# Node-table write-out on the ScalarE queue: regrouped chunk pairs, interleaved with the hidden-layer activations

A Trainium2 kernel in raw Bass, reviewed for correctness before it was run.

## The reference

~~~python
import numpy as np
import jax
import jax.numpy as jnp
def _softmax(x, axis=-1):
    return jax.nn.softmax(x, axis=axis)
def _gelu(x):
    return jax.nn.gelu(x, approximate=True)
def _silu(x):
    return jax.nn.silu(x)
def _sigmoid(x):
    return jax.nn.sigmoid(x)
def _layernorm(x, axis=-1, eps=1e-05):
    m = jnp.mean(x, axis=axis, keepdims=True)
    v = jnp.var(x, axis=axis, keepdims=True)
    return (x - m) / jnp.sqrt(v + eps)
def _scatter_add(tgt, idx, src, axis=0):
    return tgt.at[idx].add(src)
def _segment_sum(src, seg, n):
    return jax.ops.segment_sum(src, seg, n)
kernel_name = 'mk_gnn_resnorm_d2_gnn_r32_878d0b'
def setup_inputs(seed: int=0):
    np.random.seed(seed)
    _w = jnp.asarray
    def _rec_inputs():
        import jax
        import jax.numpy as jnp
        _gk = jax.random.key(seed)
        x = -0.000202 + 1 * jax.random.normal(jax.random.fold_in(_gk, 1), (3125, 64), jnp.float32)
        _s = jax.random.randint(jax.random.fold_in(_gk, 2), (50000,), 0, 3125, jnp.int32)
        _d = jax.random.randint(jax.random.fold_in(_gk, 3), (50000,), 0, 3125, jnp.int32)
        _loop = jnp.arange(3125, dtype=jnp.int32)
        src = jnp.concatenate([_s, _d, _loop])
        dst = jnp.concatenate([_d, _s, _loop])
        _o = jnp.argsort(dst, stable=True)
        src = src[_o]
        dst = dst[_o]
        edge_attr_32 = -8.62073e-06 + 0.999901 * jax.random.normal(jax.random.fold_in(_gk, 12), (103125, 32), jnp.float32)
        return (x, src, dst, edge_attr_32)
    x, src, dst, edge_attr_32 = _rec_inputs()
    def _L0_gnn_setup():
        import jax, jax.numpy as jnp
        import numpy as np
        N_NODES = 3125
        N_EDGES = 31250
        NODE_DIM = 64
        EDGE_DIM = 32
        EPS = 1e-05
        SLOPE = 0.1
        def _mlp2(v, W1, b1, W2, b2):
            h = jax.nn.leaky_relu(v @ W1 + b1, negative_slope=SLOPE)
            return h @ W2 + b2
        key = jax.random.key(seed)
        ks = jax.random.split(key, 8)
        s = 0.05
        return {'x': jax.random.normal(ks[0], (N_NODES, NODE_DIM), dtype=jnp.float32), 'edge_attr': jax.random.normal(ks[1], (N_EDGES, EDGE_DIM), dtype=jnp.float32), 'W1n': jax.random.normal(ks[2], (NODE_DIM, 2 * NODE_DIM), dtype=jnp.float32) * s, 'b1n': jnp.zeros((2 * NODE_DIM,), dtype=jnp.float32), 'W2n': jax.random.normal(ks[3], (2 * NODE_DIM, NODE_DIM), dtype=jnp.float32) * s, 'b2n': jnp.zeros((NODE_DIM,), dtype=jnp.float32), 'W1e': jax.random.normal(ks[4], (EDGE_DIM, NODE_DIM), dtype=jnp.float32) * s, 'b1e': jnp.zeros((NODE_DIM,), dtype=jnp.float32), 'W2e': jax.random.normal(ks[5], (NODE_DIM, NODE_DIM), dtype=jnp.float32) * s, 'b2e': jnp.zeros((NODE_DIM,), dtype=jnp.float32), 'res_w': jnp.ones((1,), dtype=jnp.float32), 'dp_scale': jnp.ones((1,), dtype=jnp.float32), 'gamma': jnp.ones((NODE_DIM,), dtype=jnp.float32), 'beta': jnp.zeros((NODE_DIM,), dtype=jnp.float32), 'edge_index': jax.random.randint(ks[6], (2, N_EDGES), 0, N_NODES, dtype=jnp.int64) if jax.config.jax_enable_x64 else jax.random.randint(ks[6], (2, N_EDGES), 0, N_NODES, dtype=jnp.int32)}
    _L0_gnn_all = _L0_gnn_setup()
    _L0_gnn_in = {k: v for k, v in _L0_gnn_all.items() if k in ('W1n', 'b1n', 'W2n', 'b2n', 'W1e', 'b1e', 'W2e', 'b2e', 'res_w', 'dp_scale', 'gamma', 'beta')}
    del _L0_gnn_all
    def _L1_gnn_setup():
        import jax, jax.numpy as jnp
        import numpy as np
        N_NODES = 3125
        N_EDGES = 1250000
        IN_FEAT = 64
        OUT_FEAT = 64
        key = jax.random.key(seed)
        k_h, k_w, k_b, k_s, k_d = jax.random.split(key, 5)
        h = jax.random.normal(k_h, (N_NODES, IN_FEAT), dtype=jnp.float32)
        W = jax.random.normal(k_w, (OUT_FEAT, 2 * IN_FEAT), dtype=jnp.float32) * 0.05
        b = jax.random.normal(k_b, (OUT_FEAT,), dtype=jnp.float32) * 0.05
        src = jax.random.randint(k_s, (N_EDGES,), 0, N_NODES, dtype=jnp.int64)
        dst = jax.random.randint(k_d, (N_EDGES,), 0, N_NODES, dtype=jnp.int64)
        return {'h': h, 'W': W, 'b': b, 'src': src, 'dst': dst}
    _L1_gnn_all = _L1_gnn_setup()
    _L1_gnn_in = {k: v for k, v in _L1_gnn_all.items() if k in ('W', 'b')}
    del _L1_gnn_all
    return {'x': x, 'src': src, 'dst': dst, 'edge_attr_32': edge_attr_32, 'L0_gnn_W1n': _L0_gnn_in['W1n'], 'L0_gnn_b1n': _L0_gnn_in['b1n'], 'L0_gnn_W2n': _L0_gnn_in['W2n'], 'L0_gnn_b2n': _L0_gnn_in['b2n'], 'L0_gnn_W1e': _L0_gnn_in['W1e'], 'L0_gnn_b1e': _L0_gnn_in['b1e'], 'L0_gnn_W2e': _L0_gnn_in['W2e'], 'L0_gnn_b2e': _L0_gnn_in['b2e'], 'L0_gnn_res_w': _L0_gnn_in['res_w'], 'L0_gnn_dp_scale': _L0_gnn_in['dp_scale'], 'L0_gnn_gamma': _L0_gnn_in['gamma'], 'L0_gnn_beta': _L0_gnn_in['beta'], 'L1_gnn_W': _L1_gnn_in['W'], 'L1_gnn_b': _L1_gnn_in['b']}
def reference(x, src, dst, edge_attr_32, L0_gnn_W1n, L0_gnn_b1n, L0_gnn_W2n, L0_gnn_b2n, L0_gnn_W1e, L0_gnn_b1e, L0_gnn_W2e, L0_gnn_b2e, L0_gnn_res_w, L0_gnn_dp_scale, L0_gnn_gamma, L0_gnn_beta, L1_gnn_W, L1_gnn_b):
    import jax
    import jax.numpy as jnp
    def _L0_gnn_ref(x, edge_attr, W1n, b1n, W2n, b2n, W1e, b1e, W2e, b2e, res_w, dp_scale, gamma, beta, edge_index):
        import jax, jax.numpy as jnp
        import numpy as np
        N_NODES = 3125
        N_EDGES = 31250
        NODE_DIM = 64
        EDGE_DIM = 32
        EPS = 1e-05
        SLOPE = 0.1
        def _mlp2(v, W1, b1, W2, b2):
            h = jax.nn.leaky_relu(v @ W1 + b1, negative_slope=SLOPE)
            return h @ W2 + b2
        num_nodes = x.shape[0]
        x_t = _mlp2(x, W1n, b1n, W2n, b2n)
        e_t = _mlp2(edge_attr, W1e, b1e, W2e, b2e)
        src, dst = (edge_index[0], edge_index[1])
        msgs = x_t[src] * e_t * dp_scale
        aggregated = jax.ops.segment_sum(msgs, dst, num_segments=num_nodes)
        out = x + aggregated * res_w
        mu = jnp.mean(out, axis=-1, keepdims=True)
        var = jnp.mean(jnp.square(out - mu), axis=-1, keepdims=True)
        return (out - mu) * jax.lax.rsqrt(var + EPS) * gamma + beta
    def _L1_gnn_ref(h, W, b, src, dst):
        import jax, jax.numpy as jnp
        import numpy as np
        N_NODES = 3125
        N_EDGES = 1250000
        IN_FEAT = 64
        OUT_FEAT = 64
        n = h.shape[0]
        msum = jax.ops.segment_sum(h[src], dst, num_segments=n)
        deg = jax.ops.segment_sum(jnp.ones(src.shape, h.dtype), dst, num_segments=n)
        h_N = msum / jnp.maximum(deg, 1.0)[:, None]
        h_total = jnp.concatenate([h, h_N], axis=1)
        return h_total @ W.T + b
    edge_index = jnp.stack([src, dst])
    x = _layernorm(x + _L0_gnn_ref(x, edge_attr_32, L0_gnn_W1n, L0_gnn_b1n, L0_gnn_W2n, L0_gnn_b2n, L0_gnn_W1e, L0_gnn_b1e, L0_gnn_W2e, L0_gnn_b2e, L0_gnn_res_w, L0_gnn_dp_scale, L0_gnn_gamma, L0_gnn_beta, edge_index), axis=-1)
    x = _layernorm(x + _L1_gnn_ref(x, L1_gnn_W, L1_gnn_b, src, dst), axis=-1)
    return x
_drawn_inputs = setup_inputs
def setup_inputs(seed=0):
    import zlib
    import numpy as np
    out = dict(_drawn_inputs(seed))
    spreads = {'L0_gnn_b1n': (0.0, 0.1),
     'L0_gnn_b2n': (0.0, 0.1),
     'L0_gnn_b1e': (0.0, 0.1),
     'L0_gnn_b2e': (0.0, 0.1),
     'L0_gnn_gamma': (1.0, 0.2),
     'L0_gnn_beta': (0.0, 0.1)}
    factors = {}
    for name, (base, spread) in spreads.items():
        noise = np.random.default_rng([zlib.crc32(name.encode()), seed]).standard_normal(out[name].shape)
        drawn = base * np.exp(spread * noise) if base else spread * noise
        out[name] = jnp.asarray(drawn.astype(out[name].dtype))
    for name, factor in factors.items():
        out[name] = (out[name] * factor).astype(out[name].dtype)
    return out
~~~

## The kernel before

This version passed the check below.

Parts that the change does not touch are left out, as marked.

~~~python
from contextlib import ExitStack
import concourse.bass as bass
from concourse import mybir
F32 = mybir.dt.float32
F16 = mybir.dt.float16
BF16 = mybir.dt.bfloat16
U32 = mybir.dt.uint32
I32 = mybir.dt.int32
ALU = mybir.AluOpType
ACT = mybir.ActivationFunctionType
AX_X = mybir.AxisListType.X
P = 128
EPS = 1e-5
SLOPE = 0.1
TILES = 4
GROUP = TILES * P
SLOTS = 2
RING = 4
SPAN = 20
WARM = 6
TABLE_PARTS = 4
WINDOW = 448
PAD_DST = 1 << 14
MAX_COUNT = 256
PARTS = 3
def up(n, m):
    return -(-n // m)
def wait_from(eng, sem, count):
    if not isinstance(count, int) or count > 0:
        eng.wait_ge(sem, count)
def gnn_kernel(nc, n_edges, x_nat, x_t, src_cols, dst_rows, dst_cols, ea_t, W1n, b1n, W2n, b2n, W1e, b1e, W2e, b2e,
               res_w, dp_scale, gamma, beta, W1_t, b1, out):
    N, D = out.shape
    H = W1n.shape[1]
    FE = W1e.shape[0]
    HE = W1e.shape[1]
    BLKS = up(N, P)
    NP = BLKS * P
    GROUPS = src_cols.shape[1] // TILES
    ITERS = GROUPS // SLOTS
    LAST = up(n_edges, P) - (GROUPS - 1) * TILES
    LOOPS = GROUPS // RING - 1
    NWIN = up(N, WINDOW)
    MC = D + 1
    KEYS = BLKS * SPAN
    CB = 4
    CH = up(BLKS, CB)
    CHUNKS = [(CB * c, min(CB, BLKS - CB * c)) for c in range(CH)]
    BATCH = 5
    NBATCH = BLKS // BATCH
    PIECES = [(BATCH * n, BATCH) for n in range(NBATCH - 1)] + [(BLKS - BATCH, BATCH - 1), (BLKS - 1, 1)]
    LO, KEY, REL = range(3)
    FIRST_NODES = (CH + 1) // 2 * CB * P
    assert 0 < LAST <= TILES and NBATCH * BATCH == BLKS and KEYS <= 512 and NWIN * WINDOW <= NP
    with ExitStack() as ctx:
        def sem(name):
            return ctx.enter_context(nc.semaphore(name))
        def alloc(scope):
            return lambda name, shape, dt=F32: scope.enter_context(nc.sbuf_tensor(name, shape, dt))
        xt_table = nc.dram_tensor("xt_table", [NP, D], F32, kind="Internal")
        hw_table = nc.dram_tensor("hw_table", [NP, D], F32, kind="Internal")
        base_dram = nc.dram_tensor("base_dram", [1, GROUPS], F32, kind="Internal")
        span_dram = nc.dram_tensor("span_dram", [1, GROUPS], F32, kind="Internal")
        sb = alloc(ctx)
        w1e_bd = sb("w1e_bd", [P, 2, P])
        w2e_bd = sb("w2e_bd", [P, P])
        b2e_rows = sb("b2e_rows", [PARTS, TILES, D], BF16)
        ones_row = sb("ones_row", [PARTS, P], BF16)
        ones_col = sb("ones_col", [P, 1])
        b1e_sb = sb("b1e_sb", [P, 1])
        b1e_up = sb("b1e_up", [P, 1])
        b1e_lo = sb("b1e_lo", [P, 1])
        b2n_bc = sb("b2n_bc", [P, D])
        gam_bc = sb("gam_bc", [P, D])
        bet_bc = sb("bet_bc", [P, D])
        b1_bc = sb("b1_bc", [P, D])
        rw_bc = sb("rw_bc", [P, 2])
        scl = sb("scl", [P, 1])
        wab = sb("wab", [D, 2, D])
        ident = sb("ident", [P, P])
        eps_sb = sb("eps_sb", [P, 1])
        iota_k = sb("iota_k", [P, 512], F16)
        iota_s = sb("iota_s", [P, SPAN])
        flags = sb("flags", [P, 2], I32)
        zero_col = sb("zero_col", [P, 1])
        unused = sb("unused", [P, 1])
        aggT = sb("aggT", [MC, NP])
        early = ExitStack()
        eb = alloc(early)
        xT = eb("xT", [D, NP])
        hidT = eb("hidT", [H, NP])
        xt_sb = eb("xt_sb", [P, BLKS, D])
        rows_i = eb("rows_i", [ITERS, SLOTS, GROUP], I32)
        rows_f = eb("rows_f", [ITERS, SLOTS, GROUP])
        w1n_sb = eb("w1n_sb", [D, H])
        w2n_sb = eb("w2n_sb", [H, D])
        b1n_sb = eb("b1n_sb", [H, 1])
        b1n_lo = eb("b1n_lo", [H, 1])
        dst_i = eb("dst_i", [P, GROUPS * TILES], I32)
        low = eb("low", [ITERS, SLOTS])
        high = eb("high", [ITERS, SLOTS])
        base_bc = eb("base_bc", [P, GROUPS])
        span_bc = eb("span_bc", [P, GROUPS])
        widest = eb("widest", [P, 1])
        b2e_sb = eb("b2e_sb", [PARTS, TILES, D])
        b2e_hi = eb("b2e_hi", [PARTS, TILES, D], BF16)
        b2e_mid = eb("b2e_mid", [PARTS, TILES, D], BF16)
        b2e_lo = eb("b2e_lo", [PARTS, TILES, D], BF16)
        hi_i = eb("hi_i", [P, GROUPS * TILES], I32)
        lo_i = eb("lo_i", [P, GROUPS * TILES], I32)
        g_src = eb("g_src", [P, GROUPS * TILES], I32)
        g_dst = eb("g_dst", [P, GROUPS * TILES])
        g_dst_i = eb("g_dst_i", [P, GROUPS * TILES], I32)
        g_iota = eb("g_iota", [P, WINDOW])
        g_key = eb("g_key", [P, SLOTS, TILES])
        g_rel = eb("g_rel", [P, 2, TILES])
        g_oh = eb("g_oh", [P, 2, TILES, WINDOW])
        g_idx = eb("g_idx", [P, RING, TILES], I32)
        g_xg = eb("g_xg", [P, RING, TILES, D])
        g_msg = eb("g_msg", [P, SLOTS, TILES, MC])
        early.close()
        A = sb("A", [P, BLKS, NP], BF16)
        EARLY_BLKS = 9
        ACT_BLKS = 2
        MLP_BLKS = 2 * NP * 4 // (NP * 2)
        ROW_BLKS = (2 * NP * 4 + BLKS * D * 4 + 2 * SLOTS * GROUP * 4) // (NP * 2)
        assert 4 * (2 * NP + BLKS * D + 2 * SLOTS * GROUP + 3 * GROUPS * TILES + 2 * GROUPS + H + D + 10 * D + 16) <= EARLY_BLKS * NP * 2
        loop = ExitStack()
        lb = alloc(loop)
        src_sb = lb("src_sb", [P, GROUPS * TILES], I32)
        keys = lb("keys", [P, GROUPS * 3 * TILES], F16)
        base_i = lb("base_i", [1, GROUPS], I32)
        idx = lb("idx", [P, RING, TILES], I32)
        keyf = lb("keyf", [P, SLOTS, 3 * TILES])
        ea = lb("ea", [P, RING, P])
        hT = lb("hT", [P, SLOTS, 2, 2, P])
        xg = lb("xg", [P, RING, TILES, D])
        msg = lb("msg", [P, SLOTS, TILES, MC])
        oh_lo = lb("oh_lo", [P, SLOTS, TILES, P], BF16)
        oh_key = lb("oh_key", [P, SLOTS, TILES, KEYS], BF16)
        oh_rel = lb("oh_rel", [P, SLOTS, TILES, SPAN])
        loop.close()
        tb = alloc(ctx)
        x_sb = tb("x_sb", [P, BLKS, D])
        x1_sb = tb("x1_sb", [P, BLKS, D])
        parts = tb("parts", [P, BLKS, PARTS, D], BF16)
        sq = tb("sq", [P, 2, BATCH, D])
        res = tb("res", [P, BATCH, D])
        x1T = tb("x1T", [D, BATCH, P])
        stat = tb("stat", [P, 2, 4, BATCH])
        rdeg = tb("rdeg", [P, BLKS])
        heavy = tb("heavy", [P, BLKS])
        n_heavy = tb("n_heavy", [1, 1])
        X_FIRST = BATCH * (GROUPS * TILES // (BATCH * D))
        ps = ctx.enter_context(nc.psum_tensor("ps", [P, 8, 512], F32))
        ps_h = [ps[:, j, 0:2 * P] for j in range(SLOTS)]
        ps_e = [ps[:, 2 + j, 0:TILES * D] for j in range(SLOTS)]
        ps_a = [ps[:, 4 + j, 0:KEYS] for j in range(SLOTS)]
        ps_s = [ps[0:MC, 6 + j, 0:SPAN] for j in range(SLOTS)]
        ps_w = [ps[0:MC, 4 + j, 0:WINDOW] for j in range(2)]
        ps_t = [ps[:, 6 + j, :] for j in range(2)]
        EARLY_PAIRS = 4
        NEAR_BANKS = (0, 1, 6, 7, 2, 3, 4, 5)
# ... lines 164 to 177 left out
        node_mm = sem("node_mm")
        node_sum = sem("node_sum")
        table_written = sem("table_written")
        span_found = sem("span_found")
        span_written = sem("span_written")
# ... lines 183 to 245 left out
        def row(ap, nb=BATCH):
            return ap.rearrange("p (a d) -> p a d", a=1).to_broadcast([P, nb, D])
        def a_words(b0, b1):
            return A[:, b0:b1, :].rearrange("p b n -> p (b n)").bitcast(U32)
        CONSTS = 16 * 9
        REST = 16 * 7
# ... lines 252 to 261 left out
        def tiles_of(g):
            return LAST if isinstance(g, int) and g == GROUPS - 1 else TILES
        def row_of(v, n):
            return v.rearrange("(a d) -> a d", a=1).to_broadcast([P, n])
        def natural(table):
            return table[:, :].rearrange("(b p) d -> p b d", p=P)
        def lin_of():
# ... lines 269 to 274 left out
        def blocks_of(pair):
            return range(2 * pair, min(2 * pair + 2, BLKS))
        def x1_of(n):
            return x1_sb[:, n * BATCH:(n + 1) * BATCH, :] if 0 <= n < NBATCH else None
        def back_of(n):
            return ps_t[n % 2][:, 0:BATCH * MC].rearrange("p (b c) -> p b c", c=MC)
        @block.sync
        def _(sp):
# ... lines 283 to 286 left out
            sp.dma_start(b2n_bc[:, :], row_of(b2n, D)).then_inc(second_loaded, 16)
            sp.dma_start(xT[:, FIRST_NODES:NP], x_t[:, FIRST_NODES:NP]).then_inc(second_loaded, 16)
            sp.dma_start(src_sb[:, :], src_cols).then_inc(src_loaded, 16)
            sp.dma_start(dst_i[:, :], dst_cols).then_inc(dst_loaded, 16)
# ... lines 291 to 299 left out
            sp.wait_ge(span_found, 2)
            sp.dma_start(base_dram[:, :].rearrange("a (i j) -> (a i) j", j=SLOTS), low[:, :]).then_inc(span_written, 16)
            sp.dma_start(span_dram[:, :].rearrange("a (i j) -> (a i) j", j=SLOTS), high[:, :]).then_inc(span_written, 16)
            sp.wait_ge(span_written, 32)
            sp.dma_start(base_bc[:, :], base_dram[:, :].to_broadcast([P, GROUPS])).then_inc(span_back, 16)
            sp.dma_start(span_bc[:, :], span_dram[:, :].to_broadcast([P, GROUPS])).then_inc(span_back, 16)
            sp.dma_start(gam_bc[:, :], row_of(gamma, D)).then_inc(rest_loaded, 16)
            sp.dma_start(bet_bc[:, :], row_of(beta, D)).then_inc(rest_loaded, 16)
            sp.dma_start(b1_bc[:, :], row_of(b1, D)).then_inc(rest_loaded, 16)
            sp.dma_start(rw_bc[:, 0:1], row_of(res_w, 1)).then_inc(rest_loaded, 16)
            sp.dma_start(rw_bc[:, 1:2], row_of(dp_scale, 1)).then_inc(rest_loaded, 16)
            for half in range(2):
                sp.dma_start(wab[:, half, :], W1_t[half * D:(half + 1) * D, :]).then_inc(rest_loaded, 16)
            def load_ahead(g, j, turn):
                if exists(g + RING):
                    sp.wait_ge(h_done, g + 1)
                    sp.dma_start(ea[:, j, :], ea_t[:, bass.ds((g + RING) * P, P)]).then_inc(ea_landed[j], 16)
            steps(sp, load_ahead)
            sp.wait_ge(idx_ready, GROUPS)
            sp.dma_start(x_sb[:, 0:X_FIRST, :], x_nat[0:X_FIRST * P, :].rearrange("(b p) d -> p b d", p=P)).then_inc(x_first_back, 16)
            sp.wait_ge(sums_done, 1)
            sp.dma_start(x_sb[:, X_FIRST:BLKS, :], x_nat[X_FIRST * P:NP, :].rearrange("(b p) d -> p b d", p=P)).then_inc(x_back, 16)
            for n, (b0, nb) in enumerate(PIECES):
                sp.wait_ge(out_ready, n + 1)
                whole = min(nb, N // P - b0)
                if whole:
                    sp.dma_start(out[b0 * P:(b0 + whole) * P, :].rearrange("(b p) d -> p b d", p=P),
                                 x_sb[:, b0:b0 + whole, :]).then_inc(out_written, 16)
                if whole < nb:
                    full = (b0 + whole) * P
                    sp.dma_start(out[full:N, :], x_sb[0:N - full, b0 + whole, :]).then_inc(out_written, 16)
            sp.wait_ge(out_written, 16 * len(PIECES))
        def gather_group(table, index, rows, landed, g, j):
            for k in range(tiles_of(g)):
                nc.gpsimd.indirect_dma_start(
                    out=rows[:, j, k, :], out_offset=None, in_=table[:, :],
                    in_offset=bass.IndirectOffsetOnAxis(ap=index[:, j, k:k + 1], axis=0)).then_inc(landed[j], 16)
        @block.gpsimd
        def _(pool):
            links = [0]
            def pool_link(ins):
                links[0] += 1
                ins.then_inc(pool_chain, 1)
                pool.wait_ge(pool_chain, links[0])
            nc.gpsimd.iota(iota_k[:, :], pattern=[[1, 512]], base=0, channel_multiplier=0,
                           allow_small_or_imprecise_dtypes=True).then_inc(iotas, 1)
            nc.gpsimd.iota(iota_s[:, :], pattern=[[1, SPAN]], base=0, channel_multiplier=0,
                           allow_small_or_imprecise_dtypes=True).then_inc(iotas, 1)
            nc.gpsimd.memset(ident[:, :], 0.0).then_inc(idents, 1)
            pool.wait_ge(idents, 1)
            nc.gpsimd.affine_select(out=ident[:, :], in_=ident[:, :], compare_op=ALU.not_equal, fill=1.0,
                                    base=0, pattern=[[-1, P]], channel_multiplier=1).then_inc(idents, 1)
            nc.gpsimd.memset(a_words(EARLY_BLKS, BLKS - ACT_BLKS), 0).then_inc(a_zero, 1)
            pool.wait_ge(table_written, 16 * TABLE_PARTS)
            def gather(g, j, turn):
                pool.wait_ge(idx_ready, g + 1)
                wait_from(pool, msgs_done, g - RING + 1)
                pool.sem_inc(slot_turns, 1)
                gather_group(xt_table, idx, xg, gathered, g, j)
            steps(pool, gather)
            pool.wait_ge(rest_loaded, REST)
            for n in range(NBATCH + 2):
                if n < NBATCH:
                    y = x1_of(n)
                    pool.wait_ge(normed, n + 1)
                    pool_link(nc.gpsimd.tensor_tensor(y, y, row(gam_bc[:, :]), ALU.mult))
                    pool_link(nc.gpsimd.tensor_tensor(y, y, row(bet_bc[:, :]), ALU.add))
                    nc.gpsimd.tensor_tensor(y, y, x_sb[:, n * BATCH:(n + 1) * BATCH, :], ALU.add).then_inc(rows_mixed, 1)
                if n >= 2:
                    y = x1_of(n - 2)
                    pool.wait_ge(root_added, n - 1)
                    nc.gpsimd.tensor_tensor(y, y, row(b1_bc[:, :]), ALU.add).then_inc(bias_added, 1)
            pool.wait_ge(flag_made, 2)
            fast = nc.gpsimd.value_load(flags[0:1, 1:2], min_val=0, max_val=1)
            with pool.If(fast == 0):
                pool.wait_ge(g_table_written, 16)
                def g_gather(g, j, turn):
                    pool.wait_ge(g_idx_ready, g + 1)
                    wait_from(pool, g_msgs, g - RING + 1)
                    pool.sem_inc(slot_turns, 1)
                    gather_group(hw_table, g_idx, g_xg, g_gathered, g, j)
                steps(pool, g_gather)
        @block.scalar
        def _(act):
            def clear(words):
                nc.scalar.activation(words.bitcast(F32), zero_col[:, 0:1].to_broadcast([P, words.shape[1]]), ACT.Copy).then_inc(a_zero, 1)
            act.dma_start(rows_i[:, :, :], dst_rows.rearrange("i (j e) -> i j e", j=SLOTS)).then_inc(rows_loaded, 16)
            act.wait_ge(zeroed, 1)
            clear(a_words(BLKS - ACT_BLKS, BLKS))
            act.wait_ge(bias_ready, 1)
            for c, (b0, nb) in enumerate(CHUNKS):
                act.wait_ge(node_h, c + 1)
                nc.scalar.activation(hidT[:, b0 * P:(b0 + nb) * P], ps[:, c, 0:nb * P], ACT.Identity, bias=b1n_lo[:, 0:1],
                                     scale=SLOPE).then_inc(node_lo, 1)
            for t in range(TABLE_PARTS):
                c0, c1 = CH * t // TABLE_PARTS, CH * (t + 1) // TABLE_PARTS
                b0, b1 = CHUNKS[c0][0], sum(CHUNKS[c1 - 1])
                act.wait_ge(node_sum, c1)
                act.dma_start(natural(xt_table)[:, b0:b1, :], xt_sb[:, b0:b1, :]).then_inc(table_written, 16)
            act.wait_ge(src_loaded, 16)
            act.wait_ge(bias_ready, 3)
            def copy_idx(g, j, turn):
                wait_from(act, gathered[j], 16 * TILES * turn)
                nc.scalar.copy(idx[:, j, :], src_sb[:, bass.ds(g * TILES, TILES)]).then_inc(idx_ready, 1)
            def copy_keys(g, s):
                wait_from(act, oh_done, g - 1)
                nc.scalar.copy(keyf[:, s, :], keys[:, bass.ds(g * 3 * TILES, 3 * TILES)]).then_inc(keyf_ready, 1)
            def g_copy_key(layer, g, s):
                wait_from(act, g_rel_done[layer], NWIN * (g - 1))
                nc.scalar.copy(g_key[:, s, :], g_dst[:, bass.ds(g * TILES, TILES)]).then_inc(g_key_ready[layer], 1)
            def g_load(layer):
                act.dma_start(g_src[:, :], src_cols).then_inc(g_loaded[layer], 16)
                act.dma_start(g_dst_i[:, :], dst_cols).then_inc(g_loaded[layer], 16)
            def leaky(g, s):
                act.wait_ge(h_done, g + 1)
                wait_from(act, et_done, g - 1)
                z = ps_h[s].rearrange("p (a e) -> p a e", a=2)
                nc.scalar.activation(hT[:, s, 0, :, :], z, ACT.Relu, bias=b1e_up[:, 0:1], scale=1.0 - SLOPE)
                nc.scalar.activation(hT[:, s, 1, :, :], z, ACT.Identity, bias=b1e_lo[:, 0:1],
                                     scale=SLOPE).then_inc(leaky_done, 1)
            for j in range(RING):
                copy_idx(j, j, 0)
            act.wait_ge(node_mm, CH)
            act.wait_ge(node_act, CH)
            clear(a_words(0, MLP_BLKS))
            act.wait_ge(flag_made, 1)
            fast0 = nc.scalar.value_load(flags[0:1, 0:1], min_val=0, max_val=1)
            with act.If(fast0 == 1):
                for g in range(SLOTS):
                    copy_keys(g, g)
                    leaky(g, g)
                act.wait_ge(table_written, 16 * TABLE_PARTS)
                act.wait_ge(span_found, 2)
                clear(a_words(MLP_BLKS, ROW_BLKS))
                def ahead(g, j, turn):
                    if exists(g + RING):
                        copy_idx(g + RING, j, turn + 1)
                    if exists(g + SLOTS):
                        copy_keys(g + SLOTS, j % SLOTS)
                        leaky(g + SLOTS, j % SLOTS)
                steps(act, ahead)
            with act.Else():
                act.wait_ge(a_zero, 3)
                g_load(0)
                act.wait_ge(g_ready[0], 1)
                def g_ahead(g, j, turn):
                    g_copy_key(0, g, j % SLOTS)
                    leaky(g, j % SLOTS)
                    if exists(g + RING):
                        copy_idx(g + RING, j, turn + 1)
                steps(act, g_ahead)
            def squares(count, which, y, nb=BATCH):
                act.wait_ge(summed, count)
                nc.scalar.activation(sq[:, which, 0:nb, :], y, ACT.Square).then_inc(squared, 1)
            def roots(count, which, nb=BATCH):
                act.wait_ge(stat_ready, count)
                nc.scalar.activation(stat[:, which, 2, 0:nb], stat[:, which, 1, 0:nb], ACT.Sqrt, bias=eps_sb[:, 0:1],
                                     scale=1.0 / D).then_inc(root, 1)
            def x1_transposed(n):
                act.wait_ge(x1t_done, n + 1)
                wait_from(act, lin_done, n)
                nc.scalar.copy(x1T[:, :, :], x1t_of()).then_inc(x1t_copied, 1)
            def part_one(n):
                act.wait_ge(lin_done, n + 1)
                nc.scalar.copy(parts[:, n * BATCH:(n + 1) * BATCH, 0, :], lin_of()[:, :, 1, :]).then_inc(part_hi, 1)
            def part_two(n):
                act.wait_ge(part_res, n + 1)
                nc.scalar.copy(parts[:, n * BATCH:(n + 1) * BATCH, 1, :], res[:, :, :]).then_inc(part_mid, 1)
                nc.scalar.copy(x1_of(n), lin_of()[:, :, 0, :]).then_inc(root_added, 1)
            nc.scalar.activation(unused[:, :], eps_sb[:, :], ACT.Sqrt)
            for n in range(NBATCH + 2):
                first, second, last = n < NBATCH, 1 <= n <= NBATCH, n >= 2
                count = (n if n < 1 else 2 * n - 1)
                rows, before = x1_of(n), x1_of(n - 1)
                if first:
                    squares(count + 1, 0, rows)
                if second:
                    squares(count + first + 1, 1, before)
                if first:
                    roots(count + 1, 0)
                if last:
                    part_one(n - 2)
                if second:
                    roots(count + first + 1, 1)
                if last:
                    part_two(n - 2)
                if second:
                    x1_transposed(n - 1)
            act.wait_ge(flag_made, 2)
            fast1 = nc.scalar.value_load(flags[0:1, 1:2], min_val=0, max_val=1)
            with act.If(fast1 == 0):
                g_load(1)
                act.wait_ge(g_table, 1)
                act.dma_start(natural(hw_table), x_sb[:, :, :]).then_inc(g_table_written, 16)
                act.wait_ge(g_ready[1], 1)
                def g_copies(g, j, turn):
# ... lines 496 to 499 left out
            for n, (b0, nb) in enumerate(PIECES):
                squares(2 * NBATCH + n + 1, 0, x_sb[:, b0:b0 + nb, :], nb)
                roots(2 * NBATCH + n + 1, 0, nb)
        @block.tensor
        def _(pe):
# ... lines 505 to 508 left out
            def node_hidden(c):
                b0, nb = CHUNKS[c]
                nc.tensor.matmul(ps[:, c, 0:nb * P], w1n_sb[:, :], xT[:, b0 * P:(b0 + nb) * P], start=True,
                                 stop=True).then_inc(node_h, 1)
            def node_rows(c):
                b0, nb = CHUNKS[c]
                pe.wait_ge(node_act, c + 1)
                for t in range(nb):
# ... lines 517 to 519 left out
            pe.wait_ge(first_loaded, 16 * 3)
            for c in range(CH + 2):
                if c == 2:
                    pe.wait_ge(second_loaded, 16 * 3)
                if c < CH:
                    node_hidden(c)
                if c >= 2:
                    node_rows(c - 2)
            pe.wait_ge(node_sum, CH)
            pe.wait_ge(consts, CONSTS)
            pe.wait_ge(zeroed, 1)
# ... lines 531 to 538 left out
            def edge_rows(g, sl):
# ... lines 540 to 542 left out
                for a in range(2):
                    for part in range(2):
                        mm = nc.tensor.matmul(ps_e[sl][:, a * P:(a + 1) * P], hT[:, sl, part, a, :], w2e_bd[:, :],
                                              start=False, stop=(a == 1 and part == 1))
                mm.then_inc(et_done, 1)
            def adjacency(g, sl):
# ... lines 549 to 559 left out
            def g_windows(layer, rows, ready, g, sl):
                pe.wait_ge(ready, g + 1)
                for w in range(NWIN):
                    n = NWIN * g + w
                    b = (NWIN * sl + w) % 2
                    pe.wait_ge(g_oh_done[layer], n + 1)
                    wait_from(pe, g_added[layer], n - 1)
# ... lines 567 to 616 left out
            def neighbours(pair, h0, h1):
                for b in blocks_of(pair):
                    for hb in range(h0, h1):
                        mm = nc.tensor.matmul(near_of(b), A[:, hb, b * P:(b + 1) * P], parts[:, hb, :, :].rearrange("p s d -> p (s d)"),
                                              start=(hb == 0 and b == 2 * pair), stop=(hb == BLKS - 1 and b == blocks_of(pair)[-1]))
                return mm
            def rows(counts):
                for n in range(NBATCH):
                    if n == NBATCH - 2:
                        pe.wait_ge(heavy_found, NBATCH)
                        pe.wait_ge(x1t_copied, n)
                        nc.tensor.matmul(ps[0:1, 3, 256:256 + BLKS], ones_col[:, :], heavy[:, :], start=True,
                                         stop=True).then_inc(heavy_counted, 1)
                    linear(n)
                    if n + 3 < NBATCH:
                        back(n + 3, back_done, back_used)
                    if counts and n:
                        pe.wait_ge(parts_ready, n)
                        for pair in range(2):
                            neighbours(pair, (n - 1) * BATCH, n * BATCH)
                    if counts and n == NBATCH - 2:
                        pe.wait_ge(back_used, NBATCH)
                        for pair in range(2, EARLY_PAIRS):
                            neighbours(pair, 0, (n - 1) * BATCH)
                    if counts and n == NBATCH - 1:
                        for pair in range(2, EARLY_PAIRS):
                            neighbours(pair, (n - 2) * BATCH, n * BATCH)
                        pe.wait_ge(parts_ready, NBATCH)
                        for pair in range(EARLY_PAIRS):
                            neighbours(pair, n * BATCH, BLKS).then_inc(near_done, 1)
            fast0 = nc.tensor.value_load(flags[0:1, 0:1], min_val=0, max_val=1)
            with pe.If(fast0 == 1):
                rows(True)
            with pe.Else():
                rows(False)
            pe.wait_ge(root_added, NBATCH)
            pe.wait_ge(flag_made, 2)
            fast1 = nc.tensor.value_load(flags[0:1, 1:2], min_val=0, max_val=1)
            with pe.If(fast1 == 1):
                for pair in range(EARLY_PAIRS, up(BLKS, 2)):
                    wait_from(pe, near_used, 2 * (pair - len(NEAR_BANKS) + 1))
                    neighbours(pair, 0, BLKS).then_inc(near_done, 1)
            with pe.Else():
                def g_step(g, j, turn):
                    g_windows(1, g_msg, g_msgs, g, j % SLOTS)
                steps(pe, g_step)
                pe.wait_ge(g_added[1], NWIN * GROUPS)
                for n in range(NBATCH):
                    back(n, g_back, g_back_used)
        @block.vector
        def _(dve):
# ... lines 668 to 687 left out
            def node_leaky(c):
                b0, nb = CHUNKS[c]
                h = hidT[:, b0 * P:(b0 + nb) * P]
                dve.wait_ge(node_lo, c + 1)
                nc.vector.scalar_tensor_tensor(out=h, in0=ps[:, c, 0:nb * P], scalar=b1n_sb[:, 0:1], in1=h, op0=ALU.add,
                                               op1=ALU.max).then_inc(node_act, 1)
            def node_bias(c):
                b0, nb = CHUNKS[c]
                dve.wait_ge(node_mm, c + 1)
                nc.vector.tensor_tensor(xt_sb[:, b0:b0 + nb, :], ps[:, c, 0:nb * D].rearrange("p (b d) -> p b d", d=D),
                                        row(b2n_bc[:, :], nb), ALU.add).then_inc(node_sum, 1)
            for c in range(CH + 2):
                if c < CH:
                    node_leaky(c)
                if c == 2:
# ... lines 703 to 736 left out
            def messages(g, j, turn):
# ... lines 738 to 742 left out
                else:
                    wait_from(dve, g_win_done[0], NWIN * (g - 1))
                nc.vector.tensor_tensor(msg[:, sl, :, 0:D], ps_e[sl].rearrange("p (k d) -> p k d", d=D), xg[:, j, :, :],
                                        ALU.mult).then_inc(msgs_done, 1)
            def one_hots(g, sl):
# ... lines 748 to 751 left out
                for k in range(TILES):
                    nc.vector.tensor_scalar(oh_lo[:, sl, k, :], iota_k[:, 0:P], kf[:, LO, k:k + 1], None, ALU.is_equal)
                    nc.vector.tensor_scalar(oh_key[:, sl, k, :], iota_k[:, 0:KEYS], kf[:, KEY, k:k + 1], None, ALU.is_equal)
                nc.vector.tensor_tensor(oh_rel[:, sl, :, :], iota_s[:, :].rearrange("p (a s) -> p a s", a=1).to_broadcast([P, TILES, SPAN]),
                                        kf[:, REL, :].rearrange("p (k a) -> p k a", a=1).to_broadcast([P, TILES, SPAN]),
# ... lines 757 to 767 left out
            def g_window_sums(layer, g, sl):
                dve.wait_ge(g_key_ready[layer], g + 1)
                for w in range(NWIN):
                    n = NWIN * g + w
                    b = (NWIN * sl + w) % 2
                    nc.vector.tensor_scalar(g_rel[:, b, :], g_key[:, sl, :], float(-w * WINDOW), None, ALU.add).then_inc(g_rel_done[layer], 1)
                    dve.wait_ge(g_rel_done[layer], n + 1)
                    wait_from(dve, g_win_done[layer], n - 1)
# ... lines 776 to 778 left out
                    dve.wait_ge(g_win_done[layer], n + 1)
                    seg = aggT[:, w * WINDOW:(w + 1) * WINDOW]
                    wait_from(dve, g_added[layer], n - NWIN + 1)
                    nc.vector.tensor_tensor(seg, ps_w[b], seg, ALU.add).then_inc(g_added[layer], 1)
            def g_setup(layer):
                dve.wait_ge(g_loaded[layer], 32)
                nc.vector.tensor_copy(g_iota[:, :], iota_k[:, 0:WINDOW])
                nc.vector.tensor_copy(g_dst[:, :], g_dst_i[:, :]).then_inc(g_ready[layer], 1)
            fast0 = dve.value_load(flags[0:1, 0:1], min_val=0, max_val=1)
            with dve.If(fast0 == 1):
# ... lines 789 to 791 left out
                def step(g, j, turn):
                    messages(g, j, turn)
                    if exists(g + 1):
                        one_hots(g + 1, (j + 1) % SLOTS)
                    if isinstance(g, int) and g == 0:
                        dve.wait_ge(a_zero, 5)
                    add_windows(g, j % SLOTS)
# ... lines 799 to 801 left out
            with dve.Else():
# ... lines 803 to 807 left out
                steps(dve, g_step)
                dve.wait_ge(g_added[0], NWIN * GROUPS)
            nc.vector.sem_inc(sums_done, 1)
            def col(ap, nb=BATCH):
# ... lines 812 to 863 left out
            link(nc.vector.tensor_tensor(scl[:, :], rw_bc[:, 0:1], rw_bc[:, 1:2], ALU.mult))
            for n in range(NBATCH + 2):
                first, second, last = n < NBATCH, 1 <= n <= NBATCH, n >= 2
                rows, before = x1_of(n), x1_of(n - 1)
                if first:
                    added = residual(n)
                    sum0 = norm_sum(rows, 0, added)
                if second:
                    dve.wait_ge(rows_mixed, n)
                    sum1 = norm_sum(before, 1, links[0])
                if first:
                    norm0 = norm_centre(rows, 0, sum0)
                if second:
                    norm1 = norm_centre(before, 1, sum1)
                if first:
                    norm_spread(0, norm0)
                    norm_scale(rows, 0, norm_inverse(0, norm0)).then_inc(normed, 1)
                if second:
                    norm_spread(1, norm1)
                if n == NBATCH - 1:
                    dve.wait_ge(heavy_counted, 1)
                    link(nc.vector.tensor_reduce(n_heavy[:, :], ps[0:1, 3, 256:256 + BLKS], AX_X, ALU.add))
                    link(nc.vector.scalar_tensor_tensor(out=flags[0:1, 1:2], in0=n_heavy[:, :], scalar=0.0, in1=flags[0:1, 0:1],
                                                        op0=ALU.is_equal, op1=ALU.mult))
                    nc.vector.sem_inc(flag_made, 1)
                if last:
                    part_rest(n - 2)
                if second:
                    norm_scale(before, 1, norm_inverse(1, norm1)).then_inc(x1_ready, 1)
                if last:
                    part_last(n - 2)
            dve.wait_ge(bias_added, NBATCH)
            def finish(b0, nb, ready):
                y = x_sb[:, b0:b0 + nb, :]
# ... lines 898 to 913 left out
            with dve.Else():
# ... lines 915 to 921 left out
                def rows_passed(g, j, turn):
                    dve.wait_ge(g_gathered[j], 16 * TILES * turn + 16 * tiles_of(g))
                    wait_from(dve, g_win_done[1], NWIN * (g - 1))
                    nc.vector.tensor_copy(g_msg[:, j % SLOTS, :, 0:D], g_xg[:, j, :, :]).then_inc(g_msgs, 1)
                    g_window_sums(1, g, j % SLOTS)
                steps(dve, rows_passed)
                for n in range(NBATCH):
                    dve.wait_ge(g_back, n + 1)
                    link(nc.vector.tensor_tensor(x_sb[:, n * BATCH:(n + 1) * BATCH, :], back_of(n)[:, :, 0:D],
# ... lines 931 to 935 left out
def kernel(x, src, dst, edge_attr_32, L0_gnn_W1n, L0_gnn_b1n, L0_gnn_W2n, L0_gnn_b2n, L0_gnn_W1e, L0_gnn_b1e,
# ... lines 937 to 942 left out
    N, D = x.shape
    E, FE = edges.shape
# ... lines 945 to 956 left out
    arrays = {
# ... lines 958 to 964 left out
        "res_w": L0_gnn_res_w, "dp_scale": L0_gnn_dp_scale, "gamma": L0_gnn_gamma, "beta": L0_gnn_beta,
        "W1_t": np.ascontiguousarray(np.asarray(L1_gnn_W).T), "b1": L1_gnn_b,
    }
    arrays = {k: np.ascontiguousarray(v) for k, v in arrays.items()}
    nc = bacc.Bacc("TRN2", target_bir_lowering=False, num_devices=1)
    args = [nc.dram_tensor(k, a.shape, _mybir.dt.from_np(a.dtype), kind="ExternalInput").ap() for k, a in arrays.items()]
    args.append(nc.dram_tensor("out", (N, D), F32, kind="ExternalOutput").ap())
# ... lines 972 to 975 left out
~~~

## The change

The transformed node rows in `xt_sb` must reach the DRAM table `xt_table` before the edge loop can gather from it. The earlier version issued its four table DMAs only after all seven hidden-layer activations. This version issues the first two from inside the activation loop, as soon as two finished chunks are available and at a lag that matches the TensorE and VectorE pipelines, and sends the rest afterwards. The last DMA carries only the final one-block chunk, so the transfer that completes the table is short.

~~~diff
--- before.py
+++ after.py
@@ -50,9 +50,9 @@
     NBATCH = BLKS // BATCH
     PIECES = [(BATCH * n, BATCH) for n in range(NBATCH - 1)] + [(BLKS - BATCH, BATCH - 1), (BLKS - 1, 1)]
     LO, KEY, REL = range(3)
     FIRST_NODES = (CH + 1) // 2 * CB * P
-    assert 0 < LAST <= TILES and NBATCH * BATCH == BLKS and KEYS <= 512 and NWIN * WINDOW <= NP
+    assert 0 < LAST <= TILES and CH == 7 and NBATCH * BATCH == BLKS and KEYS <= 512 and NWIN * WINDOW <= NP
     with ExitStack() as ctx:
         def sem(name):
             return ctx.enter_context(nc.semaphore(name))
         def alloc(scope):
@@ -386,17 +386,20 @@
             act.dma_start(rows_i[:, :, :], dst_rows.rearrange("i (j e) -> i j e", j=SLOTS)).then_inc(rows_loaded, 16)
             act.wait_ge(zeroed, 1)
             clear(a_words(BLKS - ACT_BLKS, BLKS))
             act.wait_ge(bias_ready, 1)
+            def write_table(first, last):
+                b0, b1 = CHUNKS[first][0], sum(CHUNKS[last])
+                act.wait_ge(node_sum, last + 1)
+                act.dma_start(natural(xt_table)[:, b0:b1, :], xt_sb[:, b0:b1, :]).then_inc(table_written, 16)
             for c, (b0, nb) in enumerate(CHUNKS):
                 act.wait_ge(node_h, c + 1)
                 nc.scalar.activation(hidT[:, b0 * P:(b0 + nb) * P], ps[:, c, 0:nb * P], ACT.Identity, bias=b1n_lo[:, 0:1],
                                      scale=SLOPE).then_inc(node_lo, 1)
-            for t in range(TABLE_PARTS):
-                c0, c1 = CH * t // TABLE_PARTS, CH * (t + 1) // TABLE_PARTS
-                b0, b1 = CHUNKS[c0][0], sum(CHUNKS[c1 - 1])
-                act.wait_ge(node_sum, c1)
-                act.dma_start(natural(xt_table)[:, b0:b1, :], xt_sb[:, b0:b1, :]).then_inc(table_written, 16)
+                if c >= 4 and c % 2 == 0:
+                    write_table(c - 4, c - 3)
+            write_table(CH - 3, CH - 2)
+            write_table(CH - 1, CH - 1)
             act.wait_ge(src_loaded, 16)
             act.wait_ge(bias_ready, 3)
             def copy_idx(g, j, turn):
                 wait_from(act, gathered[j], 16 * TILES * turn)
~~~

## The check

The check is the build for the chip, then a run in the instruction-level simulator with its race detector on. The run must end, and the outputs must be finite and agree with the reference within bounds. The ways it can end:

A. it passes
B. a data race: two accesses to the same memory (SBUF, PSUM or DRAM) that nothing orders, a PSUM bank conflict among them
C. a semaphore race: a wait that different increments can meet, or an increment or clear that is not ordered with a wait and can change what the wait sees
D. deadlock or hang: instructions wait on each other for ever, whether the build finds the cycle, the simulator stops, or the run times out
E. NaN or inf turns up in an output or on the way
F. wrong values: finite, but they differ from the reference by more than the check allows
G. a read of memory that was never written or still holds another tile's data, or an access out of bounds
H. the build refuses the kernel: no space, an operand or instruction that the hardware rules do not allow, or a check of the builder such as low-precision accumulation
I. the chip stops the program with an error

## The review, before the run

**Deadlock.** This is the main risk, because ScalarE now waits on `node_sum` while it still owes `node_lo` increments. With N = 3125, BLKS = 25 and CH = 7, and the chunks are (0,4), (4,4), …, (20,4), (24,1).

TensorE runs h0, h1, h2, rows0, h3, rows1, h4, rows2, h5, rows3, h6, rows4, rows5, rows6. `node_hidden` has no wait on ScalarE. The visible part of VectorE's loop over `range(CH + 2)` implies leaky(c) followed by bias(c-2).

- At c = 4 ScalarE has issued `node_lo` 1 to 5 and waits for `node_sum` ≥ 2. That needs bias1, which follows leaky0 to leaky3 and so needs `node_lo` ≥ 4. It also needs rows1, which needs `node_act` ≥ 2. Both are available, with one increment to spare.
- At c = 6 all seven `node_lo` are issued and the wait is `node_sum` ≥ 4. That needs bias3 after leaky5, so `node_lo` ≥ 6. This is also available.
- The waits for 6 and 7 come after the loop, when ScalarE owes nothing more to this phase.

No cycle exists. TensorE's wait on `second_loaded` at c = 2 is fed by the sync queue, which does not depend on ScalarE here.

**DMA counts.** The calls are (0,1) at c = 4, (2,3) at c = 6, then (4,5) and (6,6). That is four DMAs and 64 increments, which matches `16 * TABLE_PARTS` on GpSimd and in ScalarE's fast branch. The visible waiters ask for the full 64, so completion order among the DMAs cannot satisfy one early.

**Coverage.** `sum(CHUNKS[last])` gives end blocks 8, 16, 24 and 25, with starts 0, 8, 16 and 24. The ranges are disjoint and cover all 25 blocks, so every row of `xt_table` is written. The added `CH == 7` assertion holds.

**`xt_sb` ordering.** VectorE writes chunk c and increments `node_sum`. Each DMA waits for `last + 1`, exactly the count that covers its last chunk. VectorE writes later chunks while an earlier DMA reads, but on disjoint bytes. The old version had the same kind of overlap.

**Reuse of early memory by `A`.** The clear of `a_words(MLP_BLKS, ROW_BLKS)` still waits for all of `table_written` and for `span_found`. The clear of `a_words(0, MLP_BLKS)` still waits for `node_mm` and `node_act` at CH. ScalarE leaves this section having seen `node_sum` ≥ 7, as before.

**PSUM.** Chunk c uses bank c, and banks 0 to 6 are not shared between chunks. Within a bank the order is hidden matmul, ScalarE read (`node_h`), VectorE read (`node_lo`), rows matmul (`node_act`), VectorE read (`node_mm`). A later activation of chunk 5 or 6 stays in that chain. Edge work in these banks waits for `node_sum` ≥ CH.

**Semaphore order.** ["Semaphore order"] `table_written` is incremented only by these DMAs in the visible code.

**Python scope.** `b0`, `b1`, `first` and `last` are local to `write_table`, so the loop's `b0, nb` are not clobbered. The function is defined before the loop that calls it.

**Shapes and numerics.** The DMA slices keep the same [128, blocks, 64] form and dtype. No arithmetic changes.

**Least trusted place.** It is the wait inside the loop at c = 4, because the tail of VectorE's loop is left out. The old code bounds the danger. ScalarE used to do nothing between its last activation and its first `node_sum` wait, so VectorE's hidden part could not have depended on later ScalarE work. The loop's `CH + 2` bound fixes the lag at two. A lag of three would still need only `node_lo` ≥ 5 for bias1, which c = 4 has already issued.

A 95%, B 1%, C 1%, D 2%, E 0.2%, F 0.3%, G 0.2%, H 0.2%, I 0.1%

Forecast: A.

## The result

The version passed the check.

## Which parts matter

Each of these was run through the same check:

- the change without its part at lines 54 to 54 (from `assert 0 < LAST <= TILES and NBATCH * BATCH == BLKS and KEYS <= 512 an`) of the kernel before: passed the check
- the change without its part at lines 394 to 398 (from `for t in range(TABLE_PARTS):`) of the kernel before: passed the check

## Why

**The wait inside the activation loop.** This is the riskiest place. ScalarE runs in order, and `act.wait_ge(node_sum, last + 1)` now stands ahead of activations that have not yet been issued. With 25 blocks in chunks of four, CH is 7.

- At c = 4 the activation comes first and brings `node_lo` to 5. `write_table(0, 1)` then waits for `node_sum` ≥ 2, which is the bias add of chunk 1.
- The bound `range(CH + 2)` in VectorE's loop points to a lag of two. On that reading the bias add of chunk 1 follows `node_leaky(3)`, which needs `node_lo` ≥ 4. One increment is to spare.
- On TensorE, `node_rows(c - 2)` puts the rows of chunk 1 after the hidden matmul of chunk 3. The visible wait in `node_rows` is for `node_act` ≥ 2, and the wait on `second_loaded` at c = 2 is fed by the sync queue.
- At c = 6 seven `node_lo` are out. `write_table(2, 3)` waits for `node_sum` ≥ 4, which needs `node_lo` ≥ 6. Again one is to spare.
- The last two waits, for 6 and 7, stand after the loop, when every `node_lo` has been issued.

On the same reading, a small slip would have closed a cycle (not run). Suppose c = 4 wrote chunks 2 and 3, so that the wait was for `node_sum` ≥ 4. ScalarE would stop there with `node_lo` at 5. The sixth increment stands later in ScalarE's own code, at c = 5, and `node_leaky(5)`, ahead of the bias add of chunk 3, waits for it.

**Coverage and count.** The four calls are (0,1), (2,3), (4,5) and (6,6). Their blocks are 0 to 8, 8 to 16, 16 to 24 and 24 to 25. Together they write the whole table and bring `table_written` to 64, which is `16 * TABLE_PARTS`.

This holds only for CH = 7, and the new `CH == 7` guards it. With CH = 6 the calls would be (0,1), (3,4) and (5,5): chunk 2 is missed, and 48 never reaches 64. With CH = 8 chunk 4 would be missed while the count still reached 64, so the wait would not show the gap. Neither was run. The run without the assertion passed, as expected at this shape, because the assertion changes no instruction.

**Reads of `xt_sb` against writes.** VectorE adds one to `node_sum` per chunk, and each DMA waits for the count of its last chunk. Later bias adds write other blocks while the DMA reads. A wait for `last` in place of `last + 1` would have let the DMA read a chunk still being written (not run).

**Reuse of the memory.** `clear(a_words(MLP_BLKS, ROW_BLKS))` covers the space of `xt_sb`. It still follows `act.wait_ge(table_written, 16 * TABLE_PARTS)`. The gather on GpSimd waits for the same full count, so the order in which the four transfers complete does not matter.

**PSUM.** Chunk c keeps bank c. The chain `node_h`, `node_lo`, `node_act`, `node_mm` orders the engines within it. Nothing in the change touches PSUM.

**What the runs decide.** The whole change passed. The version that restores the old `for t in range(TABLE_PARTS)` loop also passed, so both places for the DMAs pass this check at this shape.

They do not settle how much slack the loop really has, since part of VectorE's loop is left out. They also do not show whether the table is finished sooner.

## On a chip

The simulator pass does not show whether issuing DMAs between activations makes the chip faster, and nothing shown measures it. For correctness, the DMA page of the Trainium skill says that a completion count shared by several transfers proves all data landed only at the full total; the visible waits on `table_written` ask for that total, 64.

## The review in hindsight

The forecast was right. The step that decided it was the count at the two new waits: `node_lo` 5 against a need of 4 at c = 4, and 7 against 6 at c = 6, with the remaining waits placed after ScalarE owes nothing.

One argument is weaker than it reads: "The old code bounds the danger." In the old code all seven activations preceded the first `node_sum` wait. That rules out a need for ScalarE work that stood after those waits. It says nothing about whether the bias add of chunk 1 needs the activations at c = 5 or c = 6, which is the dependence the change newly exposes. The lag read from `range(CH + 2)`, and the case of a lag of three, worked by hand, carry that step instead.

## What to carry to other kernels

When a wait moves forward in an in-order engine's stream, list the increments that the engine has not yet issued at that point, and check that no producer of the awaited count needs one of them. That the old order worked does not settle this, because there the increments were already out. When a general loop becomes hand-picked ranges, write the ranges out for the actual size, and check both that they cover everything and that the semaphore total matches the wait. With several DMAs in flight together on one semaphore, wait for their full total.
